# A change to a kernel

A Trainium2 kernel in Tile for eight cores. Each change is traced through the code before it is run; then its result is given, and at the end why.

## The inputs

From the reference program:

~~~python
kernel_name = 'mk_xattn_seq_d1_seqx_r4_61881b'
~~~

The reference program's inputs, by name, type and shape, before any split over the cores:

~~~text
x: bfloat16 [8, 512, 320]
ctx_2048: bfloat16 [8, 1601, 512]
fside_Bx4x4_0: bfloat16 [8, 4, 4]
L0_xattn_w_q: bfloat16 [320, 320]
L0_xattn_w_k: bfloat16 [512, 320]
L0_xattn_w_v: bfloat16 [512, 320]
L0_xattn_w_k_ip: bfloat16 [512, 320]
L0_xattn_w_v_ip: bfloat16 [512, 320]
L0_xattn_w_out: bfloat16 [320, 320]
L0_xattn_b_out: bfloat16 [320]
~~~

## The kernel

This version passes the check below. Parts that the changes do not touch are left out, as marked.

~~~python
import numpy as np
import ml_dtypes
import concourse.bass as bass
import concourse.tile as tile
from concourse import mybir
from concourse.libnrt import get_dma_mask_from_physical, logical_to_physical_core_id
from concourse.libnrt import PhysicalAddress
BF = mybir.dt.bfloat16
F32 = mybir.dt.float32
ALU = mybir.AluOpType
ACTF = mybir.ActivationFunctionType
AX = mybir.AxisListType
H, DH, D, C = 20, 16, 320, 512
NQ, NK, NIP = 512, 1593, 8
NT = 12
KPAD = 1664
SHIFT = -20.0
LOW, HIGH = 1e-25, 1e30
TRI = [128, 128, 64]
STAGES = [[2 * k, 2 * k + 1] for k in range(6)]
REST = 6
def input_shard_spec():
    ax = ("core_a", "core_b", "hbm")
    return {
        "x": (ax, None, None),
        "ctx_2048": (ax, None, None),
        "fside_Bx4x4_0": (ax, None, None),
    }
def _constants():
    p = np.arange(128)
    c = np.zeros((128, 32), np.float32)
    c[:, 0:2] = ((p[:, None] % 32) // 16 == np.arange(2)).astype(np.float32)
    c[:, 4:12] = (p[:, None] // 16 == np.arange(8)).astype(np.float32)
    c[:, 12] = p % 32
    c[:, 13:17] = p[:, None] // 32 + 4 * np.arange(4)
    c[:, 17] = (p < 57).astype(np.float32)
    c[:, 18] = ((p >= 64) & (p < 121)).astype(np.float32)
    return c
def kernel(tc, ins, outs):
# ... lines 40 to 45 left out
    V, S, P, T = nc.vector, nc.scalar, nc.gpsimd, nc.tensor
# ... lines 47 to 49 left out
    with ExitStack() as st:
        pool = st.enter_context(tc.tile_pool(name="keep", bufs=1))
        wpool = st.enter_context(tc.tile_pool(name="work", bufs=2))
        pst = ExitStack()
        ppool = pst.enter_context(tc.tile_pool(name="probs", bufs=29))
        ps_s = st.enter_context(tc.psum_pool(name="ps_s", bufs=2))
        ps_p = st.enter_context(tc.psum_pool(name="ps_p", bufs=2))
        every = [pool.tile([128, 8, D], BF, name=f"every{q}") for q in range(4)]
        res = [pool.tile([128, D], BF, name=f"res{q}") for q in range(4)]
        cst = pool.tile([128, 32], F32, name="cst")
        ident = pool.tile([128, 128], BF, name="ident")
        xs = pool.tile([128, 4, D], BF, name="xs")
        cxg = [ppool.tile([128, 3, C], BF, name="cx", tag="pr") for _ in range(5)]
        cx = lambda t: cxg[t // 3][:, t % 3, :]
        zero = pool.tile([128, 512], BF, name="zero")
        wq_s = pool.tile([128, 3, 384], BF, name="wq_s")
        wk_s = pool.tile([128, 4, 384], BF, name="wk_s")
        wv_s = pool.tile([128, 4, D], BF, name="wv_s")
        wki_s = pool.tile([128, 4, D], BF, name="wki_s")
        wvi_s = pool.tile([128, 4, D], BF, name="wvi_s")
        wo_s = pool.tile([128, 3, D], BF, name="wo_s")
        wo_p = pool.tile([128, 3, D], BF, name="wo_p")
        bo_s = pool.tile([128, D], BF, name="bo_s")
        bb_s = pool.tile([128, 16], BF, name="bb_s")
        def ctx_load(eng, a, b):
            eng.dma_start(out=cxg[a // 3][:, a % 3:a % 3 + b - a, :], in_=ctx[0, a * 128:b * 128, :].rearrange("(t p) c -> p t c", p=128))
# ... lines 76 to 93 left out
        xT = pool.tile([128, 3, NQ], BF, name="xT")
        QT = pool.tile([128, 3, NQ], BF, name="QT")
        QM = [pool.tile([128, 3, 2, 128], BF, name=f"QM{q}") for q in range(4)]
        cxT = pool.tile([128, 4, KPAD], BF, name="cxT")
        cipT = pool.tile([128, 4, NIP], BF, name="cipT")
        KT = pool.tile([128, 3, KPAD], BF, name="KT")
        KP = pool.tile([128, 3, 128], BF, name="KP")
        VA = pool.tile([128, 13, H, 32], BF, name="VA")
        xb = pool.tile([128, 4, D], F32, name="xb")
        on2 = [pool.tile([128, 3, 4, 32], BF, name=f"on{k}") for k in range(2)]
        warm = pool.tile([128, 1], F32, name="warm")
# ... lines 105 to 107 left out
        with tc.manual_schedule(engines={mybir.EngineType.PE, mybir.EngineType.Activation, mybir.EngineType.DVE}):
# ... lines 109 to 126 left out
            wt = ps_s.tile([128, 3, 512], F32, name="wt", tag="sc")[:, 0, :]
            def heat(n):
                for _ in range(n):
                    T.matmul(wt, lhsT=zero[:, 0:128], rhs=zero[:], start=True, stop=True)
            def x_T(t, n):
                pt = ps_p.tile([128, 3, 2, 128], BF, name="pt", tag="pp")
                for k in range(n):
                    for c in range(3):
                        T.transpose(pt[0:TRI[c], c, k, :], xs[:, t + k, c * 128:c * 128 + TRI[c]], ident[:])
                w = n * 128
                V.tensor_copy(out=xT[:, 0:2, t * 128:t * 128 + w], in_=pt[:, 0:2, 0:n, :].rearrange("p c k q -> p c (k q)"))
                V.tensor_copy(out=xT[0:64, 2, t * 128:t * 128 + w], in_=pt[0:64, 2, 0:n, :].rearrange("p k q -> p (k q)"))
            def ctx_T(t, early=False):
                pt = ps_p.tile([128, 2, 4, 128], BF, name="pt", tag="pp")
# ... lines 141 to 147 left out
                for k in range(2):
                    if early:
                        heat(1)
                    if early and k:
                        pt = ps_p.tile([128, 2, 4, 128], BF, name="pt", tag="pp")
# ... lines 153 to 160 left out
            def q_proj(g, lo, hi):
                n = hi - lo
                pq = ps_p.tile([128, 512], F32, name="pq", tag="pp")
                for c in range(3):
                    T.matmul(pq[:, 0:n], lhsT=wq_s[0:TRI[c], c, g * 128:(g + 1) * 128], rhs=xT[0:TRI[c], c, lo:hi], start=c == 0, stop=c == 2)
                V.tensor_copy(out=QT[:, g, lo:hi], in_=pq[:, 0:n])
                if lo == 0:
                    masks(0, g)
            def masks(qb, g):
                for hb in range(2):
                    V.tensor_scalar(out=QM[qb][:, g, hb, :], in0=QT[:, g, qb * 128:(qb + 1) * 128],
                                    scalar1=cst[:, hb:hb + 1], scalar2=None, op0=ALU.mult)
            def k_proj(s, g):
                lo, n = s * 256, 256 if s < REST else 128
                pk = ps_p.tile([128, 512], F32, name="pk", tag="pp")
                for c in range(4):
                    T.matmul(pk[:, 0:n], lhsT=wk_s[:, c, g * 128:(g + 1) * 128], rhs=cxT[:, c, lo:lo + n], start=c == 0, stop=c == 3)
                V.tensor_copy(out=KT[:, g, lo:lo + n], in_=pk[:, 0:n])
                if s == REST:
                    for r in range(4):
                        V.tensor_copy(out=KP[32 * r:32 * r + 32, g, 64 * (r % 2):64 * (r % 2) + 64], in_=pk[32 * r:32 * r + 32, 0:64])
            def v_proj(t):
                pv = ps_p.tile([128, D], F32, name="pv", tag="pp")
                for c in range(4):
                    T.matmul(pv[:], lhsT=cxT[:, c, t * 128:(t + 1) * 128], rhs=wv_s[:, c, :], start=c == 0, stop=c == 3)
                V.tensor_copy(out=VA[:, t, :, 0:16], in_=pv[:].rearrange("p (h d) -> p h d", h=H))
                if t == NT:
                    va = VA[:, t, :, :].rearrange("p (u k b) d -> p u k b d", k=2, b=2)
                    for k in range(2):
                        V.tensor_scalar(out=va[:, :, k, :, :], in0=va[:, :, k, :, :],
                                        scalar1=cst[:, 17 + k:18 + k], scalar2=None, op0=ALU.mult)
            def bank_list(qb):
                r = []
                for s in range(6):
                    for g in range(2):
                        for k in range(4):
                            r.append((qb, [(g, k, 2 * s), (g, k, 2 * s + 1)]))
                    if s % 2 and qb < 3:
                        for k in range(4):
                            t = 2 * s - 2 + 2 * (k // 2)
                            r.append((qb, [(2, k, t), (2, k, t + 1)]))
                r += [(qb, [(0, 0, NT), (1, 0, NT)]), (qb, [(0, 2, NT), (1, 2, NT)])]
                if qb == 3:
                    for t in (0, 4, 8):
                        for k in range(4):
                            r.append((qb, [(2, k, t + 2 * (k // 2)), (2, k, t + 2 * (k // 2) + 1)]))
                r.append((qb, [(2, 0, NT), (2, 0, NT)]))
                return r
            banks = []
            for qb in range(4):
                banks += bank_list(qb)
            chunks = []
            k = 0
            while k < len(banks):
                n = 3
                chunks.append(list(range(k, min(k + n, len(banks)))))
                k += n
            where = {}
            def s_mm(ci, ch):
                n = len(ch)
                ps = ps_s.tile([128, 3, 2, 256], F32, name="sc", tag="sc")
                pr = ppool.tile([128, 3, 4, 128], BF, name="pr", tag="pr")
                for j in range(2):
                    for i, b in enumerate(ch):
                        qb, sl = banks[b]
                        g, r, t = sl[j]
                        if t == NT:
                            rows = slice(32 * r, 32 * r + 64)
                            lhsT = KP[rows, g, :]
                        else:
                            rows = slice(32 * r, 32 * r + 32)
                            lhsT = KT[rows, g, t * 128:(t + 1) * 128]
                        T.matmul(ps[:, i, j, :], lhsT=lhsT, rhs=QM[qb][rows, g, :, :].rearrange("p h q -> p (h q)"), start=True, stop=True,
                                 tile_position=(rows.start, 0))
                S.activation(out=pr[:, 0:n, :, :].rearrange("p n h q -> p n (h q)"), in_=ps[:, 0:n, :, :].rearrange("p n j q -> p n (j q)"),
                             func=ACTF.Exp, bias=SHIFT, scale=0.25)
                for i, b in enumerate(ch):
                    where[b] = (pr, i, ci)
            acc = {}
            seen = set()
            def av(bs):
                for j in range(2):
                    todo = []
                    for b in bs:
                        qb, sl = banks[b]
                        pr, i, _ = where[b]
                        g, r, t = sl[j]
                        if t == NT and g == 2 and j:
                            continue
                        for rr in ((r, r + 1) if t == NT else (r,)):
                            for hb in range(2):
                                todo.append((8 * g + 2 * (rr % 2 if g == 2 else rr) + hb, t, pr[:, i, 2 * j + hb, :]))
                    for h, t, rhs in todo:
                        u, hh = h // 4, h % 4
                        if (qb, u == 4) not in acc:
                            acc[qb, u == 4] = ps_p.tile([128, 1 if u == 4 else 4, 128], F32, name="acc", tag="pp")
                        a, col = acc[qb, u == 4], u % 4
                        key = (qb, u == 4, hh)
                        T.matmul(a[32 * hh:32 * hh + 32, col, :], lhsT=VA[:, t, h, :], rhs=rhs,
                                 start=key not in seen, stop=True, skip_group_check=True, tile_position=(0, 32 * hh))
                        seen.add(key)
            PI = pool.tile([128, 2, NQ], BF, name="PI")
            VWo = pool.tile([128, 2, D], BF, name="VWo")
            bdk = pool.tile([128, 3, 8, NIP], BF, name="bdk")
            bdv = pool.tile([128, 3, 8, NIP], BF, name="bdv")
            sip = pool.tile([128, 4, H, NIP], F32, name="sip")
            mx = pool.tile([128, 4, H], F32, name="mx")
            pn = pool.tile([128, 4, H, NIP], BF, name="pn")
            mk = pool.tile([128, 4, 8], F32, name="mk")
            def ip_kv(w, bd):
                if True:
                    pk = ps_p.tile([128, 3, NIP], F32, name="pki", tag="pp")
                    for g in range(3):
                        for c in range(4):
                            T.matmul(pk[0:TRI[g], g, :], lhsT=w[:, c, g * 128:g * 128 + TRI[g]], rhs=cipT[:, c, :],
                                     start=c == 0, stop=c == 3)
                    for g in range(3):
                        n = TRI[g]
                        V.tensor_tensor(out=bd[0:n, g, :, :], in0=pk[0:n, g, :].unsqueeze(1).broadcast_to([n, 8, NIP]),
                                        in1=cst[0:n, 4:12].unsqueeze(2).broadcast_to([n, 8, NIP]), op=ALU.mult)
            def ip_mask():
                bx = wpool.tile([128, 4, 4], F32, name="bx")
# ... lines 283 to 285 left out
                inx = wpool.tile([128, 4], F32, name="inx")
                tmp = wpool.tile([128, 4], F32, name="tmp4")
# ... lines 288 to 290 left out
                iny = wpool.tile([128, 4, 4], F32, name="iny")
                tm2 = wpool.tile([128, 4, 4], F32, name="tm2")
# ... lines 293 to 297 left out
                anyb = wpool.tile([128, 4], F32, name="anyb")
# ... lines 299 to 301 left out
            def ip_score(qb):
                pi = ps_p.tile([128, H, NIP], F32, name="pi", tag="pp")
                for g in range(3):
                    n = TRI[g]
                    T.matmul(pi[:, 8 * g:8 * g + n // 16, :].rearrange("p h j -> p (h j)"), lhsT=QT[0:n, g, qb * 128:(qb + 1) * 128],
                             rhs=bdk[0:n, g, 0:n // 16, :].rearrange("p h j -> p (h j)"), start=True, stop=True)
                V.scalar_tensor_tensor(out=sip[:, qb, :, :], in0=pi[:], scalar=0.25,
                                       in1=mk[:, qb, :].unsqueeze(1).broadcast_to([128, H, NIP]), op0=ALU.mult, op1=ALU.add)
            def ip_max(qb):
                V.tensor_reduce(out=mx[:, qb, :], in_=sip[:, qb], axis=AX.X, op=ALU.max)
                P.tensor_tensor(out=sip[:, qb], in0=sip[:, qb], in1=mx[:, qb, :].unsqueeze(2).broadcast_to([128, H, NIP]), op=ALU.subtract)
            def ip_exp():
                S.activation(out=sip[:], in_=sip[:], func=ACTF.Exp)
            def ip_norm(qb):
                V.tensor_reduce(out=mx[:, qb, :], in_=sip[:, qb], axis=AX.X, op=ALU.add)
                V.reciprocal(out=mx[:, qb, :], in_=mx[:, qb, :])
                P.tensor_tensor(out=pn[:, qb], in0=sip[:, qb], in1=mx[:, qb, :].unsqueeze(2).broadcast_to([128, H, NIP]), op=ALU.mult)
            def ip_T(c, n):
                pt = ps_p.tile([128, 512], BF, name="pt", tag="pp")
                for qb in range(4):
                    T.transpose(pt[0:n, qb * 128:(qb + 1) * 128],
                                pn[:, qb, 16 * c:16 * c + n // 8, :].rearrange("p h j -> p (h j)"), ident[:])
                V.tensor_copy(out=PI[0:n, c, :], in_=pt[0:n, :])
            def ip_vwo(g):
                n = TRI[g]
                o, m = ((0, 64), (64, 64), (0, 32))[g]
                pw = ps_p.tile([128, D], F32, name="pw", tag="pp")
                T.matmul(pw[o:o + m, :], lhsT=bdv[0:n, g, 0:n // 16, :].rearrange("p h j -> p (h j)"), rhs=wo_s[0:n, g, :], start=True, stop=True)
                V.tensor_copy(out=VWo[o:o + m, g // 2, :], in_=pw[o:o + m, :])
            def xb_add():
                for t in range(4):
                    P.tensor_tensor(out=xb[:, t, :], in0=xs[:, t, :], in1=bo_s[:], op=ALU.add)
            oTs = {}
            us = {}
            lall = pool.tile([128, 4, 20], F32, name="lall")
            fmine = pool.tile([1, 16], F32, name="fmine")
            fall = pool.tile([1, 8, 16], F32, name="fall")
            fbad = pool.tile([1, 1], mybir.dt.int32, name="fbad")
            ones = pool.tile([128, 1], BF, name="ones")
# ... lines 341 to 343 left out
            def fin_a(qb, last):
                if qb not in us:
                    us[qb] = wpool.tile([128, 5, 4, 32], F32, name="u")
                u = us[qb]
                lo, hi = (4, 5) if last else (0, 4)
                V.transpose(u[:, lo:hi, :, :].rearrange("p u a d -> p (u a d)"), acc[qb, last][:].rearrange("p u q -> p (u q)"))
                V.tensor_copy(out=lall[:, qb, lo * 4:hi * 4], in_=u[:, lo:hi, :, 16])
                rl = wpool.tile([128, 5, 4, 1], F32, name="rl")
                V.reciprocal(out=rl[:, lo:hi], in_=u[:, lo:hi, :, 16:17])
                on = on2[qb % 2]
                for k in range(1 if last else 2):
                    V.tensor_tensor(out=on[:, lo // 2:(hi + 1) // 2, :, 16 * k:16 * k + 16], in0=u[:, lo + k:hi:2, :, 0:16],
                                    in1=rl[:, lo + k:hi:2].broadcast_to([128, (hi - lo + 1) // 2, 4, 16]), op=ALU.mult)
                if qb not in oTs:
                    oTs[qb] = wpool.tile([128, 3, 128], BF, name="oT")
                lo, hi = (2, 3) if last else (0, 2)
                V.transpose(oTs[qb][:, lo:hi, :].rearrange("p u q -> p (u q)"), on[:, lo:hi].rearrange("p u a d -> p (u a d)"))
            def fin_ip(qb):
                po = pos[qb] = ps_p.tile([128, D], F32, name="po", tag="pp")
                qs = slice(qb * 128, (qb + 1) * 128)
                T.matmul(po[:], lhsT=PI[:, 0, qs], rhs=VWo[:, 0, :], start=True, stop=False)
                T.matmul(po[:], lhsT=PI[0:32, 1, qs], rhs=VWo[0:32, 1, :], start=False, stop=False)
            def fin_b(qb):
                fin_ip(qb)
                oT, po = oTs[qb], pos[qb]
                for u in range(3):
                    T.matmul(po[:], lhsT=oT[:, u, :], rhs=wo_p[:, u, :], start=False, stop=u == 2)
                V.tensor_tensor(out=res[qb][:], in0=po[:], in1=xb[:, qb, :], op=ALU.add)
            oks = [pool.tile([128, 1], F32, name=f"ok{k}") for k in range(2)]
            def check(src, k):
                n = src.shape[1]
                cl = wpool.tile([128, 76], F32, name="cl")
                V.tensor_scalar(out=cl[:, 0:n], in0=src, scalar1=LOW, scalar2=HIGH, op0=ALU.max, op1=ALU.min)
                V.tensor_tensor(out=cl[:, 0:n], in0=cl[:, 0:n], in1=src, op=ALU.is_equal)
                V.tensor_reduce(out=oks[k][:], in_=cl[:, 0:n], axis=AX.X, op=ALU.min)
            lflat = lall[:].rearrange("p a h -> p (a h)")
            def fin_early():
                fin_ip(3)
                for u in range(2):
                    T.matmul(pos[3][:], lhsT=oTs[3][:, u, :], rhs=wo_p[:, u, :], start=False, stop=False)
                check(lflat[:, 0:76], 0)
            def fin_last():
                fin_a(3, True)
                T.matmul(pos[3][:], lhsT=oTs[3][:, 2, :], rhs=wo_p[:, 2, :], start=False, stop=True)
                check(lflat[:, 76:80], 1)
                okb = wpool.tile([128, 1], BF, name="okb")
                V.tensor_tensor(out=okb[:], in0=oks[0][:], in1=oks[1][:], op=ALU.mult)
                V.tensor_tensor(out=res[3][:], in0=pos[3][:], in1=xb[:, 3, :], op=ALU.add)
                pc = ps_p.tile([1, 1], F32, name="pc", tag="pp")
                T.matmul(pc[:], lhsT=okb[:], rhs=ones[:], start=True, stop=True)
                V.tensor_scalar(out=fmine[:, 0:1], in0=pc[:], scalar1=127.5, scalar2=None, op0=ALU.is_ge)
                send(3)
            cst_ = ExitStack()
            cc = cst_.enter_context(tc.collective(replica_groups=[list(range(8))], shared_outs=[e[:] for e in every] + [fall[:]], sems=5))
            def send(qb):
                ev = every[qb]
                recv = cc.sems[qb]
                for arm in tc.SwitchCoreId([mybir.EngineType.Pool, mybir.EngineType.SP], n=128):
# ... lines 402 to 404 left out
                    if r:
                        mask = get_dma_mask_from_physical(int(arm) % 128, dst)
                        cc.remote_dma(ev[:, r, :], res[qb][:], remote_sem=recv, pid=pa.pnc, routing_id=pa.rid, dma_engine_mask=mask)
                    else:
                        if qb == 0:
                            cc.wait_entry_barrier(synchronizes=[])
# ... lines 411 to 415 left out
            jobs = []
            def J(name, cols, dve, deps, fn, *a, pp=True, arr=0):
                jobs.append((name, cols, dve, deps.split(), pp, arr, fn, a))
            def VF(ts):
                for t in ts:
                    J(f"v{t}", 1280, 430 if t < NT else 900, f"c{t // 2 * 2}", v_proj, t, arr=22000)
            def KF(*ks):
                for s, g in ks:
                    J(f"k{s}{g}", 512 if s == REST else 1024, 800 if s == REST else 331, f"c{2 * s}", k_proj, s, g)
            ARR = {2: 16300, 4: 17600, 6: 18600, 8: 19500, 10: 20500, 12: 20500}
            def CF(*ts):
                for t in ts:
                    J(f"c{t}", 1024 if t < NT else 512, 598, "", ctx_T, t, arr=ARR[t])
# ... lines 429 to 457 left out
            for qb in range(4):
                J(f"ips{qb}", 250, 235, "ipk ipm " + ("q0s q1s q2s" if qb > 1 else "q0r q1r q2r"), ip_score, qb)
                J(f"ipx{qb}", 0, 250, f"ips{qb}", ip_max, qb, pp=False)
            for g in range(3):
# ... lines 462 to 470 left out
            IP = "ipt0 ipt1 ipw0 ipw1 ipw2 xb"
            heat(5)
            x_T(0, 1)
            ctx_T(0, True)
            q_proj(0, 0, 128)
            k_proj(0, 0)
            q_proj(1, 0, 128)
            def needs(b):
                qb, sl = banks[b]
                r = set()
                for g, _, t in sl:
                    r.add(f"k{t // 2}{g}")
                    r.add(f"m{qb}{g}")
                return r
            groups = []
            for qb in range(4):
                own = [b for b in range(len(banks)) if banks[b][0] == qb]
                g2 = [b for b in own if banks[b][1][0][0] == 2]
                main = [b for b in own if b not in g2]
                for lst, last in ((main, False), (g2, True)):
                    part = [lst[k:k + 2] for k in range(0, len(lst), 2)]
                    for k, p in enumerate(part):
                        groups.append((p, qb, last, k == 0, k == len(part) - 1))
            nch = len(chunks)
            SEM_PD, SEM_DP, SEM_AP, SEM_PA, SWITCH, EXP = 200, 100, 174, 200, 109, 1331
            LAGHI, SLOTS = 63, 28
# ... lines 497 to 499 left out
            TICK = 3413.0
            banks_pp = [15300.0, 15600.0]
            held = {}
            exp_end = []
            left = [len(c) for c in chunks]
            INF = 1e12
            def cyc(t):
                k = int(t // TICK)
                if tick.get(k - 1, 0) < 3060 and t > 17066:
                    return 1 / 1.2
                return 1 / 1.95
            def pe(mode, cols, start, weight):
                t = max(clock["t"], start) + (SWITCH if mode != clock["mode"] else 0)
                end = t + cols * cyc(t)
                k = int(t // TICK)
                tick[k] = tick.get(k, 0) + weight
                clock["t"], clock["mode"] = end, mode
                return end
            def dve(cost, start):
                clock["dve"] = max(clock["dve"], start) + cost
                return clock["dve"]
            def freed():
                return sum(1 for c in range(len(exp_end)) if left[c] == 0)
            def cx_held():
                n = 0
                for i in range(5):
                    ts = {c for c in ([0, 2], [2, 4], [6, 8], [8, 10], [12])[i]}
                    n += not all(f"c{c}" in ready for c in ts)
                return n
            def pp_time():
                return min(banks_pp)
            def pp_take(until):
                i = banks_pp.index(min(banks_pp))
                banks_pp[i] = until
                return i
            ngrp = 0
            outs_left = [0, 1, 2, 3]
            early = False
            used = 0
            sent = set()
            while len(exp_end) < nch or ngrp < len(groups) or jobs or len(sent) < 3:
                now = clock["t"]
                c = len(exp_end)
                s_ok = c < nch and all(n in ready for b in chunks[c] for n in needs(b)) and c - freed() + cx_held() < SLOTS
                if s_ok:
                    rs = max([ready[n] + SEM_DP for b in chunks[c] for n in needs(b)] + ([exp_end[c - 2] + SEM_AP] if c > 1 else []))
                    sdur = 512 * cyc(now) + SWITCH
                    limit = max(rs, (exp_end[c - 1] if c else 0) - SEM_PA - sdur) + 60
                    if rs <= now:
                        s_mm(c, chunks[c])
                        end = pe("S", 512, rs, 384)
                        exp_end.append(max(exp_end[-1] if c else 0, end + SEM_PA) + EXP)
                        continue
                else:
                    rs, limit = INF, INF
                cand = []
                for job in jobs[:9]:
                    if all(d in ready for d in job[3]):
                        e = max([now, job[5]] + [ready[d] + SEM_DP for d in job[3]])
                        if job[4]:
                            e = max(e, pp_time() + SEM_DP)
                        if job[0] == "ipe" and e > now:
                            continue
                        cand.append((e, "job", job, job[1] * cyc(now) + SWITCH))
                for qb in range(3):
                    if qb not in sent and ("fb", qb) in held and all(n in ready for n in IP.split()):
                        e = max([now, held["fb", qb] + SEM_DP, pp_time() + SEM_DP] + [ready[n] + SEM_DP for n in IP.split()])
                        cand.insert(0, (e, "out", qb, 1600 * cyc(now) + SWITCH))
                        break
                if not early and ("fa", 3) in held and 2 in sent:
                    cand.insert(0, (max(now, held["fa", 3] + SEM_DP, pp_time() + SEM_DP), "early", None, 1280 * cyc(now) + SWITCH))
                lag = sum(len(x) for x in chunks[:c]) - used
                if ngrp < len(groups):
                    g, qb, last, first, end = groups[ngrp]
                    cs = [b // 3 for b in g]
                    vs = {f"v{t}" for b in g for _, _, t in banks[b][1]}
                    go = "m12" in ready or lag > LAGHI
                    if end and last and qb == 3 and not early:
                        go = False
                    if go and max(cs) < c and all(v in ready for v in vs):
                        e = max([now] + [exp_end[k] + SEM_AP for k in cs] + [ready[v] + SEM_DP for v in vs])
                        if first:
                            e = max(e, pp_time() + SEM_DP)
                        item = (e, "av", None, (512 if NT in [t for b in g for _, _, t in banks[b][1]] else 256) * cyc(now) + SWITCH)
                        if lag > LAGHI:
                            cand.insert(0, item)
                        else:
                            cand.append(item)
                pick = None
                for x in cand:
                    if x[0] <= now + 20 and now + x[3] <= limit:
                        pick = x
                        break
                if pick is None:
                    nxt = [x[0] for x in cand if x[0] > now and x[0] + x[3] <= limit] + [rs]
                    if min(nxt) >= INF:
                        nxt = [x[0] for x in cand]
                        assert nxt, (c, ngrp, jobs[:2], clock, banks_pp)
                    clock["t"] = max(min(nxt), now + 1)
                    continue
                _, kind, item, _ = pick
                if kind == "job":
                    jobs.remove(item)
                    name, cols, dc, deps, pp, arr, fn, a = item
                    fn(*a)
                    end = pe("F", cols, now, cols) if cols else now
                    if name == "ipe":
                        exp_end[-1] += 627
                        ready[name] = exp_end[-1]
                        continue
                    fin = dve(dc, end + SEM_PD) if dc else end
                    if pp:
                        pp_take(fin)
                    if name.startswith("ipx") or name.startswith("ipn"):
                        fin += 500
                    ready[name] = fin
                    if name == "q2":
                        ready["m02"] = fin
                elif kind == "av":
                    g, qb, last, first, end = groups[ngrp]
                    ngrp += 1
                    if first:
                        held["acc", qb, last] = pp_take(INF)
                    p = NT in [t for b in g for _, _, t in banks[b][1]]
                    fin = pe("A", 512 if p else 256, now, 512 if p else 256)
                    for b in g:
                        left[b // 3] -= 1
                    used += len(g)
                    if end and last and qb == 3:
                        av(g)
                        fin_last()
                        continue
                    av(g)
                    if end:
                        fin_a(qb, last)
                        start = max(clock["dve"], fin + SEM_PD)
                        banks_pp[held["acc", qb, last]] = start + (198 if last else 598)
                        held[("fb" if last else "fa"), qb] = dve(1000 if last else 1900, fin + SEM_PD)
                elif kind == "out":
                    fin_b(item)
                    end = pe("F", 1600, now, 1600)
                    pp_take(dve(402, end + SEM_PD))
                    send(item)
                    sent.add(item)
                else:
                    fin_early()
                    pe("F", 1280, now, 1280)
                    pp_take(INF)
                    dve(450, now)
                    early = True
        cc.remote_dma_broadcast_einops(fall[:], fmine[:], remote_sem=cc.sems[4], repeat="R p f -> S p R f")
        cc.wait_inc(cc.sems[4], 16, acquire=[fall[:]])
        cst_.close()
        fmin = wpool.tile([1, 1], F32, name="fmin")
        V.tensor_reduce(out=fmin[:], in_=fall[:].rearrange("p r f -> p (r f)"), axis=AX.X, op=ALU.min)
        V.tensor_scalar(out=fbad[:], in0=fmin[:], scalar1=0.5, scalar2=None, op0=ALU.is_lt)
        bad = nc.values_load(fbad[0:1, 0:1], min_val=0, max_val=1, skip_runtime_bounds_check_because="a comparison gives 0 or 1")
        pst.close()
        with tc.If(bad > 0, preferred_fallthrough_block=False), ExitStack() as sst:
            fpool = sst.enter_context(tc.tile_pool(name="slow", bufs=2))
            rall = fpool.tile([128, 4, D], BF, name="rall")
            with tc.For_i(0, 4, 1) as qi:
                qst = fpool.tile([128, 3, 128], BF, name="qst")
                V.tensor_copy(out=qst[:], in_=QT[:, :, bass.ds(qi * 128, 128)])
                pist = fpool.tile([128, 2, 128], BF, name="pist")
                V.tensor_copy(out=pist[:, 0, :], in_=PI[:, 0, bass.ds(qi * 128, 128)])
                V.tensor_copy(out=pist[0:32, 1, :], in_=PI[0:32, 1, bass.ds(qi * 128, 128)])
                onq = fpool.tile([128, H, DH], BF, name="onq")
                for h in range(H):
                    g, k = h // 8, h % 8
                    off = 64 * ((k // 2) % 2)
                    qm = fpool.tile([128, 128], BF, name="qm")
                    V.tensor_scalar(out=qm[:], in0=qst[:, g, :], scalar1=cst[:, 4 + k:5 + k], scalar2=None, op0=ALU.mult)
                    sa = ps_s.tile([128, 3, 512], F32, name="sa", tag="sc")
                    for j in range(3):
                        T.matmul(sa[:, j, :], lhsT=qm[:], rhs=KT[:, g, j * 512:(j + 1) * 512], start=True, stop=True)
                    sb = ps_s.tile([128, 3, 512], F32, name="sb", tag="sc")
                    T.matmul(sb[:, 0, 0:57], lhsT=qm[:], rhs=KT[:, g, 1536:1593], start=True, stop=True)
                    m2 = fpool.tile([128, 2], F32, name="m2")
                    V.tensor_reduce(out=m2[:, 0:1], in_=sa[:].rearrange("p a k -> p (a k)"), axis=AX.X, op=ALU.max)
                    V.tensor_reduce(out=m2[:, 1:2], in_=sb[:, 0, 0:57], axis=AX.X, op=ALU.max)
                    mb = fpool.tile([128, 1], F32, name="mb")
                    V.tensor_reduce(out=mb[:], in_=m2[:], axis=AX.X, op=ALU.max)
                    V.tensor_scalar(out=mb[:], in0=mb[:], scalar1=-0.25, scalar2=None, op0=ALU.mult)
                    pa = fpool.tile([128, 12, 128], BF, name="pa")
                    pb = fpool.tile([128, 128], BF, name="pb")
                    V.memset(pb[:], 0.0)
                    S.activation(out=pa[:].rearrange("p a k -> p (a k)"), in_=sa[:].rearrange("p a k -> p (a k)"), func=ACTF.Exp, bias=mb[:], scale=0.25)
                    S.activation(out=pb[:, off:off + 57], in_=sb[:, 0, 0:57], func=ACTF.Exp, bias=mb[:], scale=0.25)
                    pT = fpool.tile([128, 12, 128], BF, name="pT")
                    pT2 = fpool.tile([128, 128], BF, name="pT2")
                    for lo, hi in ((0, 6), (6, 13)):
                        tp = ps_p.tile([128, 7, 128], BF, name="tp", tag="pp")
                        for t in range(lo, hi):
                            T.transpose(tp[:, t - lo, :], pa[:, t, :] if t < NT else pb[:], ident[:])
                        V.tensor_copy(out=pT[:, lo:min(hi, NT), :], in_=tp[:, 0:min(hi, NT) - lo, :])
                        if hi > NT:
                            V.tensor_copy(out=pT2[:], in_=tp[:, NT - lo, :])
                    oa = ps_p.tile([128, 32], F32, name="oa", tag="pp")
                    for t in range(13):
                        T.matmul(oa[:], lhsT=pT[:, t, :] if t < NT else pT2[:], rhs=VA[:, t, h, :], start=t == 0, stop=t == NT)
                    r1 = fpool.tile([128, 1], F32, name="r1")
                    V.reciprocal(out=r1[:], in_=oa[:, 16:17])
                    V.tensor_scalar(out=onq[:, h, :], in0=oa[:, 0:16], scalar1=r1[:], scalar2=None, op0=ALU.mult)
                tp = ps_p.tile([128, 3, 128], BF, name="tp2", tag="pp")
                onf = onq[:].rearrange("p h d -> p (h d)")
                for c in range(3):
                    T.transpose(tp[0:TRI[c], c, :], onf[:, c * 128:c * 128 + TRI[c]], ident[:])
                oq = fpool.tile([128, 3, 128], BF, name="oq")
                V.tensor_copy(out=oq[:, 0:2, :], in_=tp[:, 0:2, :])
                V.tensor_copy(out=oq[0:64, 2, :], in_=tp[0:64, 2, :])
                po = ps_p.tile([128, D], F32, name="pq2", tag="pp")
                T.matmul(po[:], lhsT=pist[:, 0, :], rhs=VWo[:, 0, :], start=True, stop=False)
                T.matmul(po[:], lhsT=pist[0:32, 1, :], rhs=VWo[0:32, 1, :], start=False, stop=False)
                for c in range(3):
                    n = TRI[c]
                    T.matmul(po[:], lhsT=oq[0:n, c, :], rhs=wo_s[0:n, c, :], start=False, stop=c == 2)
                V.tensor_tensor(out=rall[:, bass.ds(qi, 1), :].rearrange("p a d -> p (a d)"), in0=po[:],
                                in1=xb[:, bass.ds(qi, 1), :].rearrange("p a d -> p (a d)"), op=ALU.add)
            with tc.collective(replica_groups=[list(range(8))], shared_outs=[e[:] for e in every], sems=1) as c2:
                for qb in range(4):
                    c2.remote_dma_broadcast_einops(every[qb][:], rall[:, qb, :], remote_sem=c2.sems[0], repeat="R p f -> S p R f")
                c2.wait_inc(c2.sems[0], 64, acquire=[e[:] for e in every])
            for qb in range(4):
                nc.sync.dma_start(out=every_out[:, qb, :, :], in_=every[qb][:])
~~~

## The check

Each version is built for the chip and then run in the instruction-level simulator with its race detector on. The run must end, and the outputs must be finite and agree with the reference within bounds. A version can fail by a data race, a semaphore race, a deadlock, NaN or inf, wrong values, a read of memory that it has not written, or a refusal by the build. The simulator fills memory that was never written with NaN and refuses most reads of bytes that still belong to an earlier tile. Tile gives a tile its slot at its first write; tiles of one tag take their slots in the order in which the code first writes them, while other ready work may be reordered; a deadlock over slots is found when the kernel is built. The race detector takes semaphore waits and drains, with what follows from them, as order. Queue order serves between TensorE's matmuls and transposes, except in the row-tile case below; on another engine it does not order a compute instruction's write after an earlier compute instruction's read, whatever the distance. It also counts as data races, when nothing orders them, two engines on one PSUM bank and 32-partition quadrant, reads included; two matmuls from different row tiles of one tiling mode into one bank and quadrant; and two Pool instructions in which different Q7 cores both read or both write the same 16 partitions, the cores being counted from each operand's start partition. A wait on an engine's compute instruction covers its earlier compute instructions. Most reads of SBUF or PSUM bytes last written under another tensor's name are refused, padding included.

## Change 1, to the kernel above

~~~diff
--- before.py
+++ after.py
@@ -194,17 +194,19 @@
                 for s in range(6):
                     for g in range(2):
                         for k in range(4):
-                            r.append((qb, [(g, k, 2 * s), (g, k, 2 * s + 1)]))
+                            r.append([(qb, g, k, 2 * s), (qb, g, k, 2 * s + 1)])
                     if s % 2 and qb < 3:
                         for k in range(4):
                             t = 2 * s - 2 + 2 * (k // 2)
-                            r.append((qb, [(2, k, t), (2, k, t + 1)]))
-                r += [(qb, [(0, 0, NT), (1, 0, NT)]), (qb, [(0, 2, NT), (1, 2, NT)])]
+                            r.append([(qb, 2, k, t), (qb, 2, k, t + 1)])
+                r += [[(qb, 0, 0, NT), (qb, 1, 0, NT)], [(qb, 0, 2, NT), (qb, 1, 2, NT)]]
                 if qb == 3:
-                    for t in (0, 4, 8):
+                    for t in range(0, 12, 4):
                         for k in range(4):
-                            r.append((qb, [(2, k, t + 2 * (k // 2)), (2, k, t + 2 * (k // 2) + 1)]))
-                r.append((qb, [(2, 0, NT), (2, 0, NT)]))
+                            o = t + 2 * (k // 2) + k % 2
+                            r.append([(qb, 2, 2 * (k // 2), o), (qb, 2, 2 * (k // 2) + 1, o)])
+                if qb % 2 == 0:
+                    r.append([(qb, 2, 0, NT), (qb + 1, 2, 0, NT)])
                 return r
             banks = []
             for qb in range(4):
@@ -222,8 +224,7 @@
                 pr = ppool.tile([128, 3, 4, 128], BF, name="pr", tag="pr")
                 for j in range(2):
                     for i, b in enumerate(ch):
-                        qb, sl = banks[b]
-                        g, r, t = sl[j]
+                        qb, g, r, t = banks[b][j]
                         if t == NT:
                             rows = slice(32 * r, 32 * r + 64)
                             lhsT = KP[rows, g, :]
@@ -241,12 +242,11 @@
             def av(bs):
                 for j in range(2):
                     todo = []
-                    for b in bs:
-                        qb, sl = banks[b]
+                    for b, jj in bs:
+                        if jj != j:
+                            continue
                         pr, i, _ = where[b]
-                        g, r, t = sl[j]
-                        if t == NT and g == 2 and j:
-                            continue
+                        qb, g, r, t = banks[b][j]
                         for rr in ((r, r + 1) if t == NT else (r,)):
                             for hb in range(2):
                                 todo.append((8 * g + 2 * (rr % 2 if g == 2 else rr) + hb, t, pr[:, i, 2 * j + hb, :]))
@@ -347,7 +347,6 @@
                 u = us[qb]
                 lo, hi = (4, 5) if last else (0, 4)
                 V.transpose(u[:, lo:hi, :, :].rearrange("p u a d -> p (u a d)"), acc[qb, last][:].rearrange("p u q -> p (u q)"))
-                V.tensor_copy(out=lall[:, qb, lo * 4:hi * 4], in_=u[:, lo:hi, :, 16])
                 rl = wpool.tile([128, 5, 4, 1], F32, name="rl")
                 V.reciprocal(out=rl[:, lo:hi], in_=u[:, lo:hi, :, 16:17])
                 on = on2[qb % 2]
@@ -358,6 +357,8 @@
                     oTs[qb] = wpool.tile([128, 3, 128], BF, name="oT")
                 lo, hi = (2, 3) if last else (0, 2)
                 V.transpose(oTs[qb][:, lo:hi, :].rearrange("p u q -> p (u q)"), on[:, lo:hi].rearrange("p u a d -> p (u a d)"))
+                if qb < 3 or not last:
+                    V.tensor_copy(out=lall[:, qb, 16 if last else 0:20 if last else 16], in_=us[qb][:, 4 if last else 0:5 if last else 4, :, 16])
             def fin_ip(qb):
                 po = pos[qb] = ps_p.tile([128, D], F32, name="po", tag="pp")
                 qs = slice(qb * 128, (qb + 1) * 128)
@@ -385,7 +386,7 @@
             def fin_last():
                 fin_a(3, True)
                 T.matmul(pos[3][:], lhsT=oTs[3][:, 2, :], rhs=wo_p[:, 2, :], start=False, stop=True)
-                check(lflat[:, 76:80], 1)
+                check(us[3][:, 4, :, 16], 1)
                 okb = wpool.tile([128, 1], BF, name="okb")
                 V.tensor_tensor(out=okb[:], in0=oks[0][:], in1=oks[1][:], op=ALU.mult)
                 V.tensor_tensor(out=res[3][:], in0=pos[3][:], in1=xb[:, 3, :], op=ALU.add)
@@ -476,21 +477,24 @@
             k_proj(0, 0)
             q_proj(1, 0, 128)
             def needs(b):
-                qb, sl = banks[b]
                 r = set()
-                for g, _, t in sl:
+                for qb, g, _, t in banks[b]:
                     r.add(f"k{t // 2}{g}")
                     r.add(f"m{qb}{g}")
                 return r
             groups = []
             for qb in range(4):
-                own = [b for b in range(len(banks)) if banks[b][0] == qb]
-                g2 = [b for b in own if banks[b][1][0][0] == 2]
-                main = [b for b in own if b not in g2]
+                own = [(b, [j for j in range(2) if banks[b][j][0] == qb]) for b in range(len(banks))]
+                own = [x for x in own if x[1]]
+                g2 = [x for x in own if banks[x[0]][0][1] == 2]
+                main = [x for x in own if x not in g2]
                 for lst, last in ((main, False), (g2, True)):
-                    part = [lst[k:k + 2] for k in range(0, len(lst), 2)]
+                    if qb == 3 and last:
+                        part = [lst[k:k + 2] for k in range(0, len(lst) - 1, 2)] + [lst[-1:]]
+                    else:
+                        part = [lst[k:k + 2] for k in range(0, len(lst), 2)]
                     for k, p in enumerate(part):
-                        groups.append((p, qb, last, k == 0, k == len(part) - 1))
+                        groups.append(([(b, j) for b, js in p for j in js], qb, last, k == 0, k == len(part) - 1))
             nch = len(chunks)
             SEM_PD, SEM_DP, SEM_AP, SEM_PA, SWITCH, EXP = 200, 100, 174, 200, 109, 1331
             LAGHI, SLOTS = 63, 28
@@ -501,7 +505,7 @@
             banks_pp = [15300.0, 15600.0]
             held = {}
             exp_end = []
-            left = [len(c) for c in chunks]
+            left = [2 * len(c) for c in chunks]
             INF = 1e12
             def cyc(t):
                 k = int(t // TICK)
@@ -548,7 +552,7 @@
                     if rs <= now:
                         s_mm(c, chunks[c])
                         end = pe("S", 512, rs, 384)
-                        exp_end.append(max(exp_end[-1] if c else 0, end + SEM_PA) + EXP)
+                        exp_end.append(max(exp_end[-1] if c else 0, end + SEM_PA) + EXP * len(chunks[c]) / 3)
                         continue
                 else:
                     rs, limit = INF, INF
@@ -571,8 +575,9 @@
                 lag = sum(len(x) for x in chunks[:c]) - used
                 if ngrp < len(groups):
                     g, qb, last, first, end = groups[ngrp]
-                    cs = [b // 3 for b in g]
-                    vs = {f"v{t}" for b in g for _, _, t in banks[b][1]}
+                    cs = [b // 3 for b, _ in g]
+                    vs = {f"v{banks[b][j][3]}" for b, j in g}
+                    acols = sum(128 if banks[b][j][3] == NT else 64 for b, j in g)
                     go = "m12" in ready or lag > LAGHI
                     if end and last and qb == 3 and not early:
                         go = False
@@ -580,7 +585,7 @@
                         e = max([now] + [exp_end[k] + SEM_AP for k in cs] + [ready[v] + SEM_DP for v in vs])
                         if first:
                             e = max(e, pp_time() + SEM_DP)
-                        item = (e, "av", None, (512 if NT in [t for b in g for _, _, t in banks[b][1]] else 256) * cyc(now) + SWITCH)
+                        item = (e, "av", None, acols * cyc(now) + SWITCH)
                         if lag > LAGHI:
                             cand.insert(0, item)
                         else:
@@ -620,11 +625,10 @@
                     ngrp += 1
                     if first:
                         held["acc", qb, last] = pp_take(INF)
-                    p = NT in [t for b in g for _, _, t in banks[b][1]]
-                    fin = pe("A", 512 if p else 256, now, 512 if p else 256)
-                    for b in g:
+                    fin = pe("A", acols, now, acols)
+                    for b, _ in g:
                         left[b // 3] -= 1
-                    used += len(g)
+                    used += len(g) / 2
                     if end and last and qb == 3:
                         av(g)
                         fin_last()
@@ -656,25 +660,39 @@
         bad = nc.values_load(fbad[0:1, 0:1], min_val=0, max_val=1, skip_runtime_bounds_check_because="a comparison gives 0 or 1")
         pst.close()
         with tc.If(bad > 0, preferred_fallthrough_block=False), ExitStack() as sst:
+            fkeep = sst.enter_context(tc.tile_pool(name="slow1", bufs=1))
             fpool = sst.enter_context(tc.tile_pool(name="slow", bufs=2))
-            rall = fpool.tile([128, 4, D], BF, name="rall")
+            rall = fkeep.tile([128, 4, D], BF, name="rall")
+            KU = fkeep.tile([128, 5, NK], BF, name="KU")
+            QU = fkeep.tile([128, 5, NQ], BF, name="QU")
+            cu = fkeep.tile([128, H], F32, name="cu")
+            for u in range(5):
+                V.tensor_copy(out=KU[:, u, :], in_=KT[:, u // 2, 0:NK])
+                V.tensor_copy(out=QU[:, u, :], in_=QT[:, u // 2, :])
+                V.tensor_copy(out=cu[:, 4 * u:4 * u + 4], in_=cst[:, 4 + 4 * (u % 2):8 + 4 * (u % 2)])
             with tc.For_i(0, 4, 1) as qi:
-                qst = fpool.tile([128, 3, 128], BF, name="qst")
-                V.tensor_copy(out=qst[:], in_=QT[:, :, bass.ds(qi * 128, 128)])
                 pist = fpool.tile([128, 2, 128], BF, name="pist")
                 V.tensor_copy(out=pist[:, 0, :], in_=PI[:, 0, bass.ds(qi * 128, 128)])
                 V.tensor_copy(out=pist[0:32, 1, :], in_=PI[0:32, 1, bass.ds(qi * 128, 128)])
                 onq = fpool.tile([128, H, DH], BF, name="onq")
-                for h in range(H):
-                    g, k = h // 8, h % 8
-                    off = 64 * ((k // 2) % 2)
+                with tc.For_i(0, 5, 1) as ui:
+                  ku = fpool.tile([128, NK], BF, name="ku")
+                  V.tensor_copy(out=ku[:], in_=KU[:, bass.ds(ui, 1), :].rearrange("p a k -> p (a k)"))
+                  qu = fpool.tile([128, 128], BF, name="qu")
+                  V.tensor_copy(out=qu[:], in_=QU[:, bass.ds(ui, 1), bass.ds(qi * 128, 128)].rearrange("p a k -> p (a k)"))
+                  with tc.For_i(0, 4, 1) as ki:
+                    hh = ui * 4 + ki
+                    cc1 = fpool.tile([128, 1], F32, name="cc1")
+                    V.tensor_copy(out=cc1[:], in_=cu[:, bass.ds(hh, 1)])
+                    vh = fpool.tile([128, 13, 32], BF, name="vh")
+                    V.tensor_copy(out=vh[:], in_=VA[:, :, bass.ds(hh, 1), :].rearrange("p t a d -> p t (a d)"))
                     qm = fpool.tile([128, 128], BF, name="qm")
-                    V.tensor_scalar(out=qm[:], in0=qst[:, g, :], scalar1=cst[:, 4 + k:5 + k], scalar2=None, op0=ALU.mult)
+                    V.tensor_scalar(out=qm[:], in0=qu[:], scalar1=cc1[:], scalar2=None, op0=ALU.mult)
                     sa = ps_s.tile([128, 3, 512], F32, name="sa", tag="sc")
                     for j in range(3):
-                        T.matmul(sa[:, j, :], lhsT=qm[:], rhs=KT[:, g, j * 512:(j + 1) * 512], start=True, stop=True)
+                        T.matmul(sa[:, j, :], lhsT=qm[:], rhs=ku[:, j * 512:(j + 1) * 512], start=True, stop=True)
                     sb = ps_s.tile([128, 3, 512], F32, name="sb", tag="sc")
-                    T.matmul(sb[:, 0, 0:57], lhsT=qm[:], rhs=KT[:, g, 1536:1593], start=True, stop=True)
+                    T.matmul(sb[:, 0, 0:57], lhsT=qm[:], rhs=ku[:, 1536:1593], start=True, stop=True)
                     m2 = fpool.tile([128, 2], F32, name="m2")
                     V.tensor_reduce(out=m2[:, 0:1], in_=sa[:].rearrange("p a k -> p (a k)"), axis=AX.X, op=ALU.max)
                     V.tensor_reduce(out=m2[:, 1:2], in_=sb[:, 0, 0:57], axis=AX.X, op=ALU.max)
@@ -685,7 +703,8 @@
                     pb = fpool.tile([128, 128], BF, name="pb")
                     V.memset(pb[:], 0.0)
                     S.activation(out=pa[:].rearrange("p a k -> p (a k)"), in_=sa[:].rearrange("p a k -> p (a k)"), func=ACTF.Exp, bias=mb[:], scale=0.25)
-                    S.activation(out=pb[:, off:off + 57], in_=sb[:, 0, 0:57], func=ACTF.Exp, bias=mb[:], scale=0.25)
+                    for off in (0, 64):
+                        S.activation(out=pb[:, off:off + 57], in_=sb[:, 0, 0:57], func=ACTF.Exp, bias=mb[:], scale=0.25)
                     pT = fpool.tile([128, 12, 128], BF, name="pT")
                     pT2 = fpool.tile([128, 128], BF, name="pT2")
                     for lo, hi in ((0, 6), (6, 13)):
@@ -697,10 +716,10 @@
                             V.tensor_copy(out=pT2[:], in_=tp[:, NT - lo, :])
                     oa = ps_p.tile([128, 32], F32, name="oa", tag="pp")
                     for t in range(13):
-                        T.matmul(oa[:], lhsT=pT[:, t, :] if t < NT else pT2[:], rhs=VA[:, t, h, :], start=t == 0, stop=t == NT)
+                        T.matmul(oa[:], lhsT=pT[:, t, :] if t < NT else pT2[:], rhs=vh[:, t, :], start=t == 0, stop=t == NT)
                     r1 = fpool.tile([128, 1], F32, name="r1")
                     V.reciprocal(out=r1[:], in_=oa[:, 16:17])
-                    V.tensor_scalar(out=onq[:, h, :], in0=oa[:, 0:16], scalar1=r1[:], scalar2=None, op0=ALU.mult)
+                    V.tensor_scalar(out=onq[:, bass.ds(hh, 1), :].rearrange("p a d -> p (a d)"), in0=oa[:, 0:16], scalar1=r1[:], scalar2=None, op0=ALU.mult)
                 tp = ps_p.tile([128, 3, 128], BF, name="tp2", tag="pp")
                 onf = onq[:].rearrange("p h d -> p (h d)")
                 for c in range(3):
~~~

### Trace

1. Hunks in diff order.
   - `bank_list`: slot descriptors become `(qb, g, r, t)`. The qb 3 loop for g = 2 now pairs two strips per bank. The NT bank for g = 2 is shared by qb and qb+1.
   - `s_mm`: unpacks `banks[b][j]`. It writes `ps` (tag "sc", three PSUM banks) and `pr` (tag "pr").
   - `av`: takes `(b, j)` pairs and writes the `acc` tiles, tag "pp".
   - `fin_a`: the copy to `lall` moves to the end and is dropped for qb 3 last.
   - `fin_last`: `check` reads `us[3][:, 4, :, 16]`.
   - `needs`/`groups`: reworked for pairs; the last group of qb 3 is a single bank.
   - Planner: `left`, EXP, `acols` and `used` are scaled.
   - Slow path: new `KU`, `QU`, `cu`, `ku`, `qu`, `cc1`, `vh`; nested `For_i`; `pb` is filled at two offsets.

2. Coverage of the new qb 3 list. With `o = t + 2 * (k // 2) + k % 2` and t = 0: k = 0 gives strips 0, 1 at tile 0; k = 1 gives strips 0, 1 at tile 1; k = 2 gives strips 2, 3 at tile 2; k = 3 gives strips 2, 3 at tile 3. In `av`, `rr % 2` maps strips 0, 2 to heads 16, 17 and strips 1, 3 to heads 18, 19. Every tile gets both head pairs exactly once, as before. At t = 8, k = 3, o = 11. The values are complete.

3. Bank counts. qb 0: 48 + 12 + 2 + 1 = 63. qb 1: 62. qb 2: 63. qb 3: 48 + 2 + 12 = 62. The total is 250, so there are 84 chunks of three, the last holding only bank 249. qb 3 starts at index 188; its g = 2 banks are 238 to 249. Chunk 79 is 237, 238, 239; chunks 80 to 82 are 240 to 248; chunk 83 is 249. For the single-bank chunk, `pr[:, 0:n]` and `ps[:, 0:n]` limit the exp to what was written, so no unwritten bytes are read.

4. Which PSUM bank does each score matmul hit? `ps` is `[128, 3, 2, 256]` F32: index i spans 2 * 256 * 4 = 2048 bytes, one bank. Both j halves of a descriptor pair therefore share bank i, and each output covers 128 partitions, all four quadrants. The row tile comes from `rows = slice(32 * r, 32 * r + 32)` and `tile_position=(rows.start, 0)`.
   - In the old lists both halves of every pair had the same r: `(g, k, 2*s), (g, k, 2*s+1)`; NT pairs r = 0, 0 and r = 2, 2; the qb 3 list k, k. Each bank was written from one row tile.
   - In the new shared NT pair, r is 0 and 0, so the row tile is the same; that one is sound.
   - In the new qb 3 pair, r is `2 * (k // 2)` and `2 * (k // 2) + 1`, which are different row tiles: rows 0 and 32, or rows 64 and 96.

5. Is anything between those two writes? In chunk 83, `for j ... for i` issues bank 249, j = 0 at tile_position (64, 0) and immediately j = 1 at (96, 0), both K = 32 and into the same bank and quadrants, in different columns. In chunk 80, bank 240 is written at j = 0 from row 64, then banks 241 and 242, then bank 240 again at j = 1 from row 96; all are 32-row tiles, so the tiling mode does not change in between. No engine but TensorE touches `ps` until the exp, so there is no wait in between. The Trainium skill's PSUM page says different row tiles cannot access one PSUM bank at the same time, that software must synchronise them, and that disjoint columns still collide. Tile leaves queue order only between two TensorE instructions, and the check's text excludes row tiles from what queue order serves. This is a race on every schedule, once in each g = 2 bank of chunks 80 to 83. Chunk 79 mixes in a 64-row NT bank 237 and need not be decided.

6. `av` with pairs. `acc[qb, ...]` uses the qb left over from the loop; every `(b, j)` of a group carries the group's qb, so the key is right. For qb 3 last the list is bank 187 with j = 1, then 238 to 249: 13 entries, six pairs and a single. The first group, at j = 0, starts heads 16, 17 (hh 0, 1) from bank 238. At j = 1 the NT slot touches hh 0 to 3, giving hh 2 and 3 their `start`. These are separate quadrants, so no partial sum is cleared. Could the AV matmuls have the same row-tile fault? All use 128 rows with `tile_position=(0, 32 * hh)`: one row tile, and distinct hh land in distinct quadrants.

7. Shared NT bank lifetime. Bank 62 sits in chunk 20 and needs `m02` and `m12`; its qb 1 half is consumed only in qb 1's last groups. `left` counts two per bank, and `left[b // 3] -= 1` per pair, so chunk 20 stays counted as held until then. That costs one slot against SLOTS = 28 and `bufs=29`. No cycle shows in the printed lines; the job that gives `m12` is left out, so the planner's path is not decided here.

8. `fin_a` and `check`. `lall[:, 3, 16:20]` is now never written, but `check(lflat[:, 0:76], 0)` stops at 76 = 3 * 20 + 16. `check(us[3][:, 4, :, 16], 1)` has shape [128, 4], so n = 4, and the transpose in `fin_a(3, True)` wrote that slice. Both close.

9. Slow path. `KU` is 5 * 1593 * 2 = 15930 bytes, `QU` 5120, `rall` 2560; `pst.close()` has released 29 * 3072 bytes of probs. `KT[:, u // 2, 0:NK]` and `QT` are written by the projections. `cu` takes columns 4 to 12 of `cst`: u even gives 4:8, u odd 8:12, matching `4 + k`. Filling `pb` at 0 and 64 is harmless in value, since the V rows of tile NT are zeroed by `cst[:, 17 + k]` for the wrong half. `V` operands are SBUF or PSUM and legal.

10. Forecast. The certain fault is step 5: two score matmuls from row tiles 64 and 96 (or 0 and 32) into one bank and quadrant with only queue order between them. The planner's assertion is merely possible. The run is expected to be stopped by the race detector as a PSUM conflict in the qb 3 g = 2 chunks.

Verdict before the run: it fails with a data race (chance of passing: 4 in 100).

### Result

The version failed with a data race.

~~~text
concourse.bass_interp.WorkerRaceCondition: Worker process crashed during simulation: 1 (exit code 1), 2 (exit code 1), 3 (exit code 1), 4 (exit code 1), 5 (exit code 1), 6 (exit code 1), 7 (exit code 1), 8 (exit code 1)
Worker 1 raised bass_rust.PsumBankConflict: PSUM bank conflict (core 0): PE WRITE(sc_2959) and the earlier PE WRITE(sc_2959) both use PSUM bank 1, partitions 0-31, and nothing orders them: the earlier instruction is PE instruction #3440 and engine PE is only synchronized with PE instructions through #3376. PSUM collision: two Tensor Engine matmuls from different row tiles (stationary operands at SBUF partitions 0 and 32, tiling mode 32x128) write the same PSUM bank quadrant (partitions 0-127 and 0-127) without ordering. The PE array runs different row tiles of one tiling mode concurrently; on  [cut]
Prior Instruction I-2962 :  PE Matmult out=[dt.float32@sc_2959_set+512:[[1536, 128], [1, 256]]] in=[dt.bfloat16@QM3_158_set+512:[[768, 32], [1, 256]], dt.bfloat16@KT_161_set+3328:[[4992, 32], [1, 128]]] start_tensor_calc=True stop_tensor_calc=True tile_size=(32, 128) tile_position=(0, 0) ldweights=False  layer=timed_kernel
Current Instruction I-2965 :  PE Matmult out=[dt.float32@sc_2959_set+768:[[1536, 128], [1, 256]]] in=[dt.bfloat16@QM3_158_set+25088:[[768, 32], [1, 256]], dt.bfloat16@KT_161_set+163072:[[4992, 32], [1, 128]]] start_tensor_calc=True stop_tensor_calc=True tile_size=(32, 128) tile_position=(32, 0) ldweights=False  layer=timed_kernel
Prior Instruction Traceback:
File "kernel.py", line 553, in kernel
s_mm(c, chunks[c])
File "kernel.py", line 234, in s_mm
T.matmul(ps[:, i, j, :], lhsT=lhsT, rhs=QM[qb][rows, g, :, :].rearrange("p h q -> p (h q)"), start=True, stop=True,
~~~

## Trying a fix

Step 5 holds. Offsets 512 and 768 of `sc_2959` are both halves of bank 238 (i = 1), in chunk 79, from rows 0 and 32 at tile 0; the race detector does not count the 64-row bank 237 between them as order. Both halves need one strip; only the `qb == 3` list breaks this.

~~~diff
--- before.py
+++ after.py
@@ -204,6 +204,6 @@
                     for t in range(0, 12, 4):
                         for k in range(4):
-                            o = t + 2 * (k // 2) + k % 2
-                            r.append([(qb, 2, 2 * (k // 2), o), (qb, 2, 2 * (k // 2) + 1, o)])
+                            o = t + 2 * (k // 2)
+                            r.append([(qb, 2, k, o), (qb, 2, k, o + 1)])
                 if qb % 2 == 0:
                     r.append([(qb, 2, 0, NT), (qb + 1, 2, 0, NT)])
~~~

Every bank's two halves now come from one strip, so each PSUM bank is written from one row tile. Strips 0, 1 cover tiles t, t + 1 and strips 2, 3 cover t + 2, t + 3, so coverage stays complete. The count stays 250 banks and the shared NT pairs remain. The main risk is a fault hidden behind the race, in the pair groups' tail or in the new nested loops of the slow path; their lines traced clean. Chance of passing: 85 in 100.

The patched version passed the check.

The pass confirms that one strip per bank removes the conflict; the patched version was not run on a chip. The patch cures the fault and adds no wait. It gives up only the pairing of two strips in one bank in the `qb == 3` list; the NT banks shared by qb and qb + 1, the reworked groups and the looped slow path stay, and no run tested any of them alone.

## Why change 1 failed

The rule is that of the message and of the Trainium skill's PSUM page: matmuls from different row tiles of one tiling mode may not write one bank and quadrant unordered. Before the change, strip k in both halves gave each bank one row tile, so queue order served.

A run on the chip would likely be harmed too: the page measured error 1004 for such writes at four or more fp32 columns; here there are 256 (not run).

The trace in hindsight. Step 5 decided it, resting on step 4's bank arithmetic and row tiles; both hold.

Step 5 is incomplete: "Chunk 79 mixes in a 64-row NT bank 237 and need not be decided" sets aside the chunk that the message names. Banks 238 and 239 belong to the fault as well, which makes twelve faulty banks, 238 to 249, of which chunks 80 to 83 hold ten.

The results also settle step 10's "merely possible" planner assertion: both versions were built and simulated. Step 7 rested partly on a left-out job. The slow path in step 9 stands unchanged in the patched version.

To carry over. When a change repacks matmuls so that two outputs share a PSUM bank, compare the start partitions of their stationary operands: different row tiles of one tiling mode writing one bank and quadrant need a wait or an explicit drain between them, or banks of their own; queue order or disjoint columns do not replace that.
